# A change to a kernel

A Trainium2 kernel in Tile for eight cores. Each change is traced through the code before it is run; then its result is given, and at the end why.

## The inputs

From the reference program:

~~~python
kernel_name = 'mk_seq_postln_d1_jaxref_r8_22d9c9'
_drawn_inputs = setup_float32
def setup_float32(seed: int=0):
    np.random.seed(seed)
    _w = jnp.asarray
    def _L0_attn_setup():
        import jax, jax.numpy as jnp
        import numpy as np
        B, S, E, H, Dh = (2, 256, 128, 16, 64)
        key = jax.random.key(0)
        ks = jax.random.split(key, 8)
        w = 0.02
        return {'x': jax.random.normal(ks[0], (B, S, E), jnp.float32), 'Wq': jax.random.normal(ks[1], (H, Dh, E), jnp.float32) * w, 'bq': jax.random.normal(ks[2], (H, Dh), jnp.float32) * w, 'Wk': jax.random.normal(ks[3], (H, Dh, E), jnp.float32) * w, 'bk': jax.random.normal(ks[4], (H, Dh), jnp.float32) * w, 'Wv': jax.random.normal(ks[5], (H, Dh, E), jnp.float32) * w, 'bv': jax.random.normal(ks[6], (H, Dh), jnp.float32) * w, 'proj': jax.random.normal(ks[7], (H * Dh, E), jnp.float32) * w}
    _L0_attn_in = _L0_attn_setup()
    def _L0_ffn_setup():
        import jax, jax.numpy as jnp
        import numpy as np
        B, S, H = (2, 128, 128)
        E, I = (16, 64)
        TOP_K = 2
        N_SHARED = 2
        SCALE = 1.0
        IS = I * N_SHARED
        key = jax.random.key(0)
        ks = jax.random.split(key, 8)
        sd = 0.02
        return {'hidden_states': jax.random.normal(ks[0], (B, S, H), jnp.float32), 'gate_w': jax.random.normal(ks[1], (E, H), jnp.float32) * sd, 'w_gate': jax.random.normal(ks[2], (E, H, I), jnp.float32) * sd, 'w_up': jax.random.normal(ks[3], (E, H, I), jnp.float32) * sd, 'w_down': jax.random.normal(ks[4], (E, I, H), jnp.float32) * sd, 'ws_gate': jax.random.normal(ks[5], (H, IS), jnp.float32) * sd, 'ws_up': jax.random.normal(ks[6], (H, IS), jnp.float32) * sd, 'ws_down': jax.random.normal(ks[7], (IS, H), jnp.float32) * sd}
    _L0_ffn_in = _L0_ffn_setup()
    _d = {'L0_attn_x': _L0_attn_in['x'], 'L0_attn_Wq': _L0_attn_in['Wq'], 'L0_attn_bq': _L0_attn_in['bq'], 'L0_attn_Wk': _L0_attn_in['Wk'], 'L0_attn_bk': _L0_attn_in['bk'], 'L0_attn_Wv': _L0_attn_in['Wv'], 'L0_attn_bv': _L0_attn_in['bv'], 'L0_attn_proj': _L0_attn_in['proj'], 'L0_ffn_gate_w': _L0_ffn_in['gate_w'], 'L0_ffn_w_gate': _L0_ffn_in['w_gate'], 'L0_ffn_w_up': _L0_ffn_in['w_up'], 'L0_ffn_w_down': _L0_ffn_in['w_down'], 'L0_ffn_ws_gate': _L0_ffn_in['ws_gate'], 'L0_ffn_ws_up': _L0_ffn_in['ws_up'], 'L0_ffn_ws_down': _L0_ffn_in['ws_down']}
    _x0 = _d['L0_attn_x']
    _d['L0_attn_x'] = jax.random.normal(jax.random.fold_in(jax.random.key(0), 1), (4, 1024, 128), dtype=_x0.dtype)
    del _x0
    return _d
def setup_float32(seed=0):
    import zlib
    import numpy as np
    out = dict(_drawn_inputs(seed))
    spreads = {}
    factors = {'L0_attn_Wq': 8.0,
     'L0_attn_bq': 8.0,
     'L0_attn_Wk': 8.0,
     'L0_attn_bk': 8.0,
     'L0_attn_Wv': 8.0,
     'L0_attn_bv': 8.0,
     'L0_attn_proj': 8.0,
     'L0_ffn_gate_w': 8.0,
     'L0_ffn_w_gate': 8.0,
     'L0_ffn_w_up': 8.0,
     'L0_ffn_w_down': 8.0,
     'L0_ffn_ws_gate': 8.0,
     'L0_ffn_ws_up': 8.0,
     'L0_ffn_ws_down': 8.0}
    for name, (base, spread) in spreads.items():
        noise = np.random.default_rng([zlib.crc32(name.encode()), seed]).standard_normal(out[name].shape)
        drawn = base * np.exp(spread * noise) if base else spread * noise
        out[name] = jnp.asarray(drawn.astype(out[name].dtype))
    for name, factor in factors.items():
        out[name] = (out[name] * factor).astype(out[name].dtype)
    return out
def setup_inputs():
    return {k: jnp.asarray(v).astype(jnp.bfloat16) for k, v in setup_float32(0).items()}
~~~

## The kernel

This version passes the check below.

~~~python
import numpy as np
import concourse.bass as bass
import concourse.tile as tile
from concourse import mybir
F32 = mybir.dt.float32
BF = mybir.dt.bfloat16
ALU = mybir.AluOpType
ACTF = mybir.ActivationFunctionType
def input_shard_spec():
    return {
        "L0_attn_x": (("core_a", "core_b"), None, None),
        "L0_attn_Wq": ("hbm", None, None),
        "L0_attn_Wk": ("hbm", None, None),
        "L0_attn_Wv": ("hbm", None, None),
        "L0_attn_bq": ("hbm", None),
        "L0_attn_bv": ("hbm", None),
    }
def kernel(tc, ins, outs):
    nc = tc.nc
    out = outs[0]
    x = ins["L0_attn_x"]
    sel_np = np.zeros((128, 9, 128), np.float32)
    for c in range(8):
        sel_np[c, c, 0:64] = 1.0
        sel_np[8 + c, c, 64:128] = 1.0
    sel_np[16, 8, :] = 1.0
    sel_dr = nc.inline_tensor(sel_np, name="sel_c")
    with (
        tc.tile_pool(name="const", bufs=1) as cp,
        tc.tile_pool(name="work", bufs=2) as wp,
        tc.tile_pool(name="pp", bufs=6) as pp,
        tc.psum_pool(name="ps_s", bufs=3) as ps_s,
        tc.psum_pool(name="ps_o", bufs=2) as ps_o,
        tc.psum_pool(name="ps_m", bufs=3) as ps_m,
        tc.manual_schedule(engines={mybir.EngineType.PE, mybir.EngineType.Activation}),
    ):
        x_sb = cp.tile([128, 4, 2, 128], BF, name="x_sb")
        wq = cp.tile([64, 8, 128], BF, name="wq")
        wk = cp.tile([64, 8, 128], BF, name="wk")
        wv = cp.tile([128, 4, 128], BF, name="wv")
        bq = cp.tile([64, 8], BF, name="bq")
        bv = cp.tile([128, 4], BF, name="bv")
        ident_f = cp.tile([128, 128], F32, name="ident_f")
        ident = cp.tile([128, 128], BF, name="ident")
        xres = cp.tile([128, 4, 128], BF, name="xres")
        xres4 = cp.tile([64, 128], BF, name="xres4")
        projd = cp.tile([128, 16, 128], BF, name="projd")
        gw = cp.tile([16, 128], BF, name="gw")
        wg = cp.tile([128, 9, 128], BF, name="wg")
        wu = cp.tile([128, 9, 128], BF, name="wu")
        wd = cp.tile([128, 9, 128], BF, name="wd")
        sel = cp.tile([128, 9, 128], BF, name="sel")
        V = cp.tile([128, 8, 8, 66], BF, name="V")
        gwT = cp.tile([128, 16], BF, name="gwT")
        G = cp.tile([128, 8, 1024], BF, name="G")
        zT1 = cp.tile([64, 2, 16, 64], BF, name="zT1")
        bv1 = cp.tile([64, 2], BF, name="bv1")
        zT = cp.tile([128, 4, 16, 64], BF, name="zT")
        rl = cp.tile([128, 8, 8], F32, name="rl")
        mhalf = cp.tile([128, 1], F32, name="mhalf")
        ces = [cp.tile([128, 128], BF, name=f"ce{i}") for i in range(2)]
        xv = x[0].rearrange("(c p j) e -> p c j e", p=128, j=2)
        wqv = ins["L0_attn_Wq"].rearrange("h d e -> d h e")
        wkv = ins["L0_attn_Wk"].rearrange("h d e -> d h e")
        nc.sync.dma_start(out=x_sb[:, 0:2], in_=xv[:, 0:2])
        nc.sync.dma_start(out=wq[:, 0:4], in_=wqv[:, 0:4])
        nc.sync.dma_start(out=wk[:, 0:4], in_=wkv[:, 0:4])
        nc.sync.dma_start(out=x_sb[:, 2:4], in_=xv[:, 2:4])
        nc.sync.dma_start(out=bq[:], in_=ins["L0_attn_bq"].rearrange("h d -> d h"))
        nc.sync.dma_start(out=wk[:, 4:8], in_=wkv[:, 4:8])
        nc.sync.dma_start(
            out=wv[:], in_=ins["L0_attn_Wv"].rearrange("(c two) d e -> (two d) c e", two=2)
        )
        nc.sync.dma_start(out=wq[:, 4:8], in_=wqv[:, 4:8])
        nc.gpsimd.memset(ident_f[:], 1.0)
        nc.gpsimd.affine_select(
            out=ident[:], in_=ident_f[:], pattern=[[-1, 128]], compare_op=ALU.is_equal,
            fill=0.0, base=0, channel_multiplier=1,
        )
        nc.gpsimd.memset(mhalf[:], -0.5)
        for t in ces:
            nc.gpsimd.memset(t[:], 0.0)
            nc.gpsimd.memset(t[:, 16:17], 0.5)
        nc.sync.dma_start(
            out=bv[:], in_=ins["L0_attn_bv"].rearrange("(c two) d -> (two d) c", two=2)
        )
        nc.sync.dma_start(out=bv1[:], in_=ins["L0_attn_bv"][6:8, :].rearrange("h d -> d h"))
        pid = nc.sync.partition_id()
        hh = pid % 2
        nc.sync.dma_start(
            out=xres[:], in_=x[0][bass.ds(hh * 512, 512), :].rearrange("(k p) e -> p k e", p=128)
        )
        pr = ins["L0_attn_proj"].rearrange("(r d) e -> d r e", d=64)
        nc.sync.dma_start(
            out=xres4[:], in_=x[0][bass.ds(hh * 512 + 448, 64), :]
        )
        nc.sync.dma_start(out=projd[0:64], in_=pr)
        nc.sync.dma_start(out=projd[64:128], in_=pr)
        gwv = ins["L0_ffn_gate_w"].rearrange("(c two) h -> two c h", two=2)
        for e2 in range(2):
            nc.sync.dma_start(out=gw[8 * e2 : 8 * e2 + 8, :], in_=gwv[e2])
        for t, a, s in ((wg, "w_gate", "ws_gate"), (wu, "w_up", "ws_up")):
            nc.sync.dma_start(
                out=t[:, 0:8, :].rearrange("h c (e i) -> h (c e) i", e=2),
                in_=ins["L0_ffn_" + a].rearrange("e h i -> h e i"),
            )
            nc.sync.dma_start(out=t[:, 8, :], in_=ins["L0_ffn_" + s][:, :])
        nc.sync.dma_start(
            out=wd[:, 0:8, :],
            in_=ins["L0_ffn_w_down"].rearrange("(c two) i h -> (two i) c h", two=2),
        )
        nc.sync.dma_start(out=wd[:, 8, :], in_=ins["L0_ffn_ws_down"][:, :])
        nc.gpsimd.dma_start(out=sel[:], in_=sel_dr[:, :, :])
        xT = cp.tile([128, 1024], BF, name="xT")
        A = cp.tile([128, 8, 128], BF, name="A")
        gb = cp.tile([128, 8], BF, name="gb")
        wvT = cp.tile([128, 512], BF, name="wvT")
        def do_xT(half):
            xt_ps = ps_m.tile([128, 512], BF, tag="m", name="xt_ps")
            for k in range(4):
                nc.tensor.transpose(
                    xt_ps[:, k * 128 : (k + 1) * 128], x_sb[:, 2 * half + k // 2, k % 2, :], ident[:]
                )
            nc.vector.tensor_copy(
                xT[:, half * 512 : half * 512 + 512].rearrange("e (c p j) -> e c j p", c=2, j=2),
                xt_ps[:].rearrange("e (c j p) -> e c j p", c=2, j=2),
            )
        def do_A(half):
            a_ps = ps_m.tile([128, 2, 128], F32, tag="m", name="a_ps")
            for j in range(2):
                h = half * 2 + j
                nc.tensor.matmul(a_ps[:, j, :], wq[:, h, :], wk[:, h, :], start=True, stop=True)
            nc.scalar.copy(A[:, 2 * half : 2 * half + 2, :], a_ps[:])
        def do_gb():
            gb_ps = ps_m.tile([128, 8], F32, tag="m", name="gb_ps")
            for h in range(8):
                nc.tensor.matmul(
                    gb_ps[:, h : h + 1], wk[:, h, :], bq[:, h : h + 1], start=True, stop=True
                )
            nc.vector.tensor_copy(gb[:], gb_ps[:])
        def do_wvT():
            wv_ps = ps_m.tile([128, 512], BF, tag="m", name="wv_ps")
            for c in range(4):
                nc.tensor.transpose(wv_ps[:, c * 128 : (c + 1) * 128], wv[:, c, :], ident[:])
            nc.vector.tensor_copy(wvT[:], wv_ps[:])
        def do_gwT():
            gw_ps = ps_m.tile([128, 16], BF, tag="m", name="gw_ps")
            nc.tensor.transpose(gw_ps[:], gw[:], ident[0:16, 0:16])
            nc.vector.tensor_copy(gwT[:], gw_ps[:])
        def do_G(h, hf):
            g_ps = ps_m.tile([128, 512], F32, tag="m", name="g_ps")
            nc.tensor.matmul(
                g_ps[:], A[:, h, :], xT[:, hf * 512 : (hf + 1) * 512], start=True, stop=True
            )
            nc.scalar.copy(G[:, h, hf * 512 : (hf + 1) * 512], g_ps[:])
        def do_c(half):
            c_ps = ps_m.tile([128, 4, 8], F32, tag="m", name="c_ps")
            for k in range(4):
                kt = 4 * half + k
                nc.tensor.matmul(
                    c_ps[:, k, :], xT[:, kt * 128 : (kt + 1) * 128], gb[:], start=True, stop=True
                )
            nc.scalar.activation(
                V[:, 4 * half : 4 * half + 4, :, 64], c_ps[:], ACTF.Exp, scale=0.125
            )
        def do_V(kt):
            v_ps = ps_m.tile([128, 8, 64], F32, tag="m", name="v_ps")
            nc.tensor.matmul(v_ps[:], xT[:, kt * 128 : (kt + 1) * 128], wvT[:], start=True, stop=True)
            nc.vector.tensor_tensor(
                V[:, kt, :, 0:64], v_ps[:], V[:, kt, :, 64:65].to_broadcast([128, 8, 64]), op=ALU.mult
            )
        blocks = [(st, kt) for st in range(8) for kt in range(st + 1)]
        units = [
            ((2 * p, 2 * p + 1), 2 * p + a, blocks[4 * g : 4 * g + 4])
            for p in range(3) for g in range(9) for a in range(2)
        ] + [((h,), h, blocks[4 * g : 4 * g + 4]) for h in (6, 7) for g in range(9)]
        pts = {}
        otile = {}
        pending = []
        cur = [0]
        zt_left = {}
        done = {}
        def qk(i):
            _, h, bl = units[i]
            s_ps = ps_s.tile([128, 512], F32, tag="s", name="s_ps")
            for j, (st, kt) in enumerate(bl):
                nc.tensor.matmul(
                    s_ps[:, j * 128 : (j + 1) * 128],
                    xT[:, kt * 128 : (kt + 1) * 128],
                    G[:, h, st * 128 : (st + 1) * 128],
                    start=True, stop=True,
                )
            pt = pp.tile([128, 512], BF, tag="p", name="pt")
            nc.scalar.activation(pt[:], s_ps[:], ACTF.Exp, scale=0.125)
            for j, (st, kt) in enumerate(bl):
                if st == kt:
                    sl = pt[:, j * 128 : (j + 1) * 128]
                    nc.gpsimd.affine_select(
                        out=sl, in_=sl, pattern=[[1, 128]], compare_op=ALU.is_ge,
                        fill=0.0, base=0, channel_multiplier=-1,
                    )
            pts[i] = pt
        def pv(i):
            hs, h, bl = units[i]
            a = hs.index(h)
            na = len(hs)
            pt = pts.pop(i)
            for j, (st, kt) in enumerate(bl):
                q = st // 2
                first = a == 0 and st % 2 == 0 and kt == 0
                last = a == na - 1 and st % 2 == 1 and kt == st
                if first:
                    otile[hs, q] = ps_o.tile([128, 2, na, 65], F32, tag="o", name="o_ps")
                nc.tensor.matmul(
                    otile[hs, q][:, st % 2, a, :],
                    pt[:, j * 128 : (j + 1) * 128],
                    V[:, kt, h, 0:65],
                    start=first, stop=last, skip_group_check=True,
                )
                if last:
                    finish(hs, q)
        def finish(hs, q):
            na = len(hs)
            h0 = hs[0]
            o_ps = otile.pop((hs, q))
            r = rl[:, 2 * q : 2 * q + 2, h0 : h0 + na]
            nc.vector.reciprocal(r, o_ps[:, :, :, 64])
            z = wp.tile([128, 2, na, 64], BF, name=f"z{na}", bufs=4)
            nc.vector.tensor_tensor(
                z[:], o_ps[:, :, :, 0:64],
                r.unsqueeze(3).to_broadcast([128, 2, na, 64]), op=ALU.mult,
            )
            w = 64 * na
            bvs = bv[:, h0 // 2 : h0 // 2 + 1] if na == 2 else bv1[:, h0 - 6 : h0 - 5]
            def tr():
                zt_ps = ps_m.tile([w, 256], BF, tag="m", name="zt_ps")
                for s in range(2):
                    nc.tensor.transpose(
                        zt_ps[:, s * 128 : (s + 1) * 128],
                        z[:, s, :, :].rearrange("p a d -> p (a d)"), ident[:],
                    )
                dst = zT[:, h0 // 2] if na == 2 else zT1[:, h0 - 6]
                nc.vector.tensor_scalar(
                    dst[:, :, 16 * q : 16 * q + 16].rearrange("q r i -> q i r"),
                    zt_ps[:].rearrange("q (i r) -> q i r", r=16),
                    bvs, 0.125, op0=ALU.add, op1=ALU.mult,
                )
                zt_left[hs] = zt_left.get(hs, 4) - 1
                if zt_left[hs] == 0:
                    done["zt", hs] = cur[0]
            pending.append((cur[0] + 3, tr))
        def layernorm_coef(src, n):
            st6 = wp.tile([n, 6], F32, name=f"st6_{n}")
            mv = wp.tile([n, 2], F32, name=f"mv{n}")
            ve = wp.tile([n, 1], F32, name=f"ve{n}")
            rstd = wp.tile([n, 1], F32, name=f"rstd{n}")
            nc.vector.bn_stats(st6[:], src)
            nc.vector.bn_aggr(mv[:], st6[:])
            nc.vector.tensor_scalar_add(ve[:], mv[:, 1:2], 1e-5)
            nc.gpsimd.tensor_tensor(rstd[:], ve[:], mhalf[0:n, :], op=ALU.pow)
            return mv, rstd
        class Moe:
            def __init__(self, t, hs):
                self.t, self.hs = t, hs
                self.n = n = 64 * len(hs)
                self.nc4 = 512 // n
                self.hp = wp.tile([n, 128], F32, name=f"hp{n}")
                self.m3 = wp.tile([128, 9, n], BF, name=f"m3_{n}")
                self.m2 = {}
                self.th = {}
                self.gp = {}
            def y(self):
                na, n = len(self.hs), self.n
                y_ps = [ps_m.tile([128, 128], F32, tag="m", name="y_ps") for _ in range(na)]
                for r in range(16):
                    for a in range(na):
                        sl = slice(64 * a, 64 * a + 64)
                        src = zT[sl, self.hs[0] // 2, r, :] if na == 2 else zT1[:, self.hs[0] - 6, r, :]
                        nc.tensor.matmul(
                            y_ps[a][sl, :], src, projd[sl, r, :], start=(r == 0), stop=(r == 15)
                        )
                for a in range(na):
                    sl = slice(64 * a, 64 * a + 64)
                    res = xres4[:] if self.hs == (7,) else xres[sl, self.hs[0] // 2, :]
                    nc.vector.tensor_tensor(self.hp[sl, :], y_ps[a][sl, :], res, op=ALU.add)
                mv, rstd = layernorm_coef(self.hp[:], n)
                self.hb = wp.tile([n, 128], BF, name=f"hb{n}")
                nc.vector.tensor_scalar(
                    self.hb[:], self.hp[:], mv[:, 0:1], rstd[:], op0=ALU.subtract, op1=ALU.mult
                )
                self.h = wp.tile([n, 128], F32, name=f"h{n}")
                nc.gpsimd.tensor_scalar(
                    self.h[:], self.hp[:], mv[:, 0:1], rstd[:], op0=ALU.subtract, op1=ALU.mult
                )
            def ht(self):
                n = self.n
                ht_ps = ps_m.tile([128, n], BF, tag="m", name="ht_ps")
                nc.tensor.transpose(ht_ps[:], self.hb[:], ident[0:n, 0:n])
                self.hT = wp.tile([128, n], BF, name=f"hT{n}")
                nc.vector.tensor_copy(self.hT[:], ht_ps[:])
            def lg(self):
                n = self.n
                lg = ps_m.tile([n, 16], F32, tag="m", name="lg")
                nc.tensor.matmul(lg[:], self.hT[:], gwT[:], start=True, stop=True)
                m8 = wp.tile([n, 8], F32, name=f"m8_{n}")
                nc.vector.max(m8[:], lg[:])
                nm = wp.tile([n, 1], F32, name=f"nm{n}")
                nc.vector.tensor_scalar_mul(nm[:], m8[:, 0:1], -1.0)
                ex = wp.tile([n, 16], F32, name=f"ex{n}")
                ssum = wp.tile([n, 1], F32, name=f"ssum{n}")
                nc.scalar.activation(ex[:], lg[:], ACTF.Exp, bias=nm[:], accum_out=ssum[:])
                msk = wp.tile([n, 16], F32, name=f"msk{n}")
                nc.vector.scalar_tensor_tensor(
                    msk[:], lg[:], m8[:, 1:2], ex[:], op0=ALU.is_ge, op1=ALU.mult
                )
                rs = wp.tile([n, 1], F32, name=f"rs{n}")
                nc.vector.reciprocal(rs[:], ssum[:])
                self.ce = ces[self.t % 2]
                nc.vector.tensor_scalar(
                    self.ce[0:n, 0:16], msk[:], rs[:], 0.5, op0=ALU.mult, op1=ALU.mult
                )
            def ct(self):
                n = self.n
                ct_ps = ps_m.tile([128, n], BF, tag="m", name="ct_ps")
                nc.tensor.transpose(ct_ps[:], self.ce[0:n, :], ident[0:n, 0:n])
                self.cT = wp.tile([128, n], BF, name=f"cT{n}")
                nc.vector.tensor_copy(self.cT[:], ct_ps[:])
            def g(self, k):
                n, m = self.n, self.nc4
                self.gp[k] = ps_m.tile([128, m, n], F32, tag="m", name="gp")
                for j in range(m):
                    nc.tensor.matmul(self.gp[k][:, j, :], wg[:, m * k + j, :], self.hT[:], start=True, stop=True)
                self.th[k] = wp.tile([128, m, n], F32, name=f"th{n}")
                nc.scalar.activation(self.th[k][:], self.gp[k][:], ACTF.Tanh, scale=0.5)
            def u(self, k):
                n, m = self.n, self.nc4
                up = ps_m.tile([128, m, n], F32, tag="m", name="up")
                for j in range(m):
                    nc.tensor.matmul(up[:, j, :], wu[:, m * k + j, :], self.hT[:], start=True, stop=True)
                m1 = wp.tile([128, m, n], BF, name=f"m1_{n}")
                nc.vector.scalar_tensor_tensor(
                    m1[:], self.th[k][:], 1.0, self.gp[k][:], op0=ALU.add, op1=ALU.mult
                )
                self.m2[k] = wp.tile([128, m, n], BF, name=f"m2_{n}_{k}")
                nc.vector.tensor_tensor(self.m2[k][:], m1[:], up[:], op=ALU.mult)
            def cb(self, k):
                n, m = self.n, self.nc4
                cb = ps_m.tile([128, m, n], F32, tag="m", name="cb")
                for j in range(m):
                    nc.tensor.matmul(cb[:, j, :], sel[:, m * k + j, :], self.cT[:], start=True, stop=True)
                nc.vector.tensor_tensor(
                    self.m3[:, m * k : m * k + m, :], self.m2[k][:], cb[:], op=ALU.mult
                )
            def gu8(self):
                n = self.n
                gp = ps_m.tile([128, 2, n], F32, tag="m", name="gu8")
                nc.tensor.matmul(gp[:, 0, :], wg[:, 8, :], self.hT[:], start=True, stop=True)
                nc.tensor.matmul(gp[:, 1, :], wu[:, 8, :], self.hT[:], start=True, stop=True)
                th = wp.tile([128, n], F32, name=f"th8_{n}")
                nc.scalar.activation(th[:], gp[:, 0, :], ACTF.Tanh, scale=0.5)
                m1 = wp.tile([128, n], BF, name=f"m18_{n}")
                nc.vector.scalar_tensor_tensor(m1[:], th[:], 1.0, gp[:, 0, :], op0=ALU.add, op1=ALU.mult)
                nc.vector.scalar_tensor_tensor(
                    self.m3[:, 8, :], m1[:], 0.5, gp[:, 1, :], op0=ALU.mult, op1=ALU.mult
                )
            def f(self):
                n = self.n
                f_ps = ps_m.tile([n, 128], F32, tag="m", name="f_ps")
                order = [8] + list(range(8))
                for k, c in enumerate(order):
                    nc.tensor.matmul(f_ps[:], self.m3[:, c, :], wd[:, c, :], start=(k == 0), stop=(k == 8))
                o2 = wp.tile([n, 128], F32, name=f"o2_{n}")
                nc.vector.tensor_tensor(o2[:], f_ps[:], self.h[:], op=ALU.add)
                mv2, rstd2 = layernorm_coef(o2[:], n)
                outsb = cp.tile([n, 128], BF, name=f"outsb{self.t}")
                nc.vector.tensor_scalar(
                    outsb[:], o2[:], mv2[:, 0:1], rstd2[:], op0=ALU.subtract, op1=ALU.mult
                )
                recv = cp.tile([n, 8, 128], BF, name=f"recv{self.t}")
                with tc.collective(
                    replica_groups=[list(range(8))], shared_outs=[recv[:]], sems=1
                ) as cc:
                    (rs_,) = cc.sems
                    inc = cc.remote_dma_broadcast_einops(
                        recv[:], outsb[:], remote_sem=rs_, repeat="R p f -> S p R f"
                    )
                    cc.wait_inc(rs_, inc, acquire=[recv[:]])
                ov = out.rearrange("b s e -> (b s) e").rearrange("(r t) e -> t r e", r=8)
                r0 = 64 * self.hs[0]
                nc.sync.dma_start(out=ov[r0 : r0 + n], in_=recv[:])
        do_xT(0)
        do_A(0)
        do_xT(1)
        do_G(0, 0)
        do_G(1, 0)
        do_A(1)
        do_gb()
        slots = {}
        def at(i, fn, *args):
            slots.setdefault(i, []).append((fn, args))
        for kt, k in ((2, 0), (3, 2), (4, 4), (5, 6), (6, 9), (7, 11)):
            at(k, do_V, kt)
        at(0, do_G, 0, 1)
        at(1, do_G, 1, 1)
        at(5, do_A, 2)
        at(6, do_A, 3)
        for i, h, hf in (
            (8, 2, 0), (10, 2, 1), (12, 3, 0), (13, 3, 1),
            (20, 4, 0), (23, 4, 1), (24, 5, 0), (25, 5, 1),
            (38, 6, 0), (41, 6, 1), (45, 7, 0), (47, 7, 1),
        ):
            at(i, do_G, h, hf)
        at(15, do_gwT)
        jobs = []
        TILES = [(0, 1), (2, 3), (4, 5), (6,), (7,)]
        for t, hs in enumerate(TILES):
            J = lambda name, deps, cost, *args, t=t: jobs.append(
                ((t, name, *args), name, args, t, [((d if d[0] == "zt" else (t, *d)), lag) for d, lag in deps], cost)
            )
            J("y", [(("zt", hs), 2)], 1.2)
            J("ht", [(("y",), 6)], 0.1)
            J("lg", [(("ht",), 2)], 0.1)
            ks = range(2 if len(hs) == 2 else 1)
            for k in ks:
                J("g", [(("ht",), 2)] + ([(("u", k - 1), 2)] if k else []), 0.3, k)
                J("u", [(("g", k), 1)], 0.3, k)
            J("gu8", [(("u", ks[-1]), 1)], 0.15)
            J("ct", [(("lg",), 5)], 0.1)
            for k in ks:
                J("cb", [(("ct",), 2), (("u", k), 2)] + ([(("cb", k - 1), 1)] if k else []), 0.3, k)
            J("f", [(("cb", ks[-1]), 3), (("gu8",), 3)], 0.6)
        moes = {}
        def run_job(job):
            key, name, args, t, deps, cost = job
            if t not in moes:
                moes[t] = Moe(t, TILES[t])
            getattr(moes[t], name)(*args)
            done[key] = cur[0]
            jobs.remove(job)
        N = len(units)
        qk(0)
        do_wvT()
        qk(1)
        do_c(0)
        do_c(1)
        do_V(0)
        qk(2)
        do_V(1)
        for i in range(N):
            cur[0] = i
            if i + 3 < N:
                qk(i + 3)
            budget = 0.35
            while pending and pending[0][0] <= i:
                pending.pop(0)[1]()
                budget -= 0.15
            for fn, args in slots.get(i, []):
                fn(*args)
                budget -= 0.2
            for job in list(jobs):
                if budget > 0 and all(d in done and done[d] + lag <= i for d, lag in job[4]):
                    run_job(job)
                    budget -= job[5]
            pv(i)
        for _, fn in pending:
            fn()
        while jobs:
            for job in list(jobs):
                if all(d in done for d, lag in job[4]):
                    run_job(job)
~~~

## The check

Each version is built for the chip and then run in the instruction-level simulator with its race detector on. The run must end, and the outputs must be finite and agree with the reference within bounds. A version can fail by a data race, a semaphore race, a deadlock, NaN or inf, wrong values, a read of memory that it has not written, or a refusal by the build. The simulator fills memory that was never written with NaN and refuses most reads of bytes that still belong to an earlier tile. Tile gives a tile its slot at its first write; tiles of one tag take their slots in the order in which the code first writes them, while other ready work may be reordered; a deadlock over slots is found when the kernel is built.

## Change 1, to the kernel above

~~~diff
--- before.py
+++ after.py
@@ -32,7 +32,7 @@
         tc.psum_pool(name="ps_s", bufs=3) as ps_s,
         tc.psum_pool(name="ps_o", bufs=2) as ps_o,
         tc.psum_pool(name="ps_m", bufs=3) as ps_m,
-        tc.manual_schedule(engines={mybir.EngineType.PE, mybir.EngineType.Activation}),
+        tc.manual_schedule(engines={mybir.EngineType.PE, mybir.EngineType.Activation, mybir.EngineType.DVE}),
     ):
         x_sb = cp.tile([128, 4, 2, 128], BF, name="x_sb")
         wq = cp.tile([64, 8, 128], BF, name="wq")
@@ -279,11 +279,17 @@
                         nc.tensor.matmul(
                             y_ps[a][sl, :], src, projd[sl, r, :], start=(r == 0), stop=(r == 15)
                         )
+                self.y_ps = y_ps
+            def hp_(self):
+                na, n, y_ps = len(self.hs), self.n, self.y_ps
                 for a in range(na):
                     sl = slice(64 * a, 64 * a + 64)
                     res = xres4[:] if self.hs == (7,) else xres[sl, self.hs[0] // 2, :]
                     nc.vector.tensor_tensor(self.hp[sl, :], y_ps[a][sl, :], res, op=ALU.add)
-                mv, rstd = layernorm_coef(self.hp[:], n)
+                self.c1 = layernorm_coef(self.hp[:], n)
+            def hb_(self):
+                n = self.n
+                mv, rstd = self.c1
                 self.hb = wp.tile([n, 128], BF, name=f"hb{n}")
                 nc.vector.tensor_scalar(
                     self.hb[:], self.hp[:], mv[:, 0:1], rstd[:], op0=ALU.subtract, op1=ALU.mult
@@ -296,19 +302,33 @@
                 n = self.n
                 ht_ps = ps_m.tile([128, n], BF, tag="m", name="ht_ps")
                 nc.tensor.transpose(ht_ps[:], self.hb[:], ident[0:n, 0:n])
-                self.hT = wp.tile([128, n], BF, name=f"hT{n}")
-                nc.vector.tensor_copy(self.hT[:], ht_ps[:])
+                self.ht_ps = ht_ps
+            def htc(self):
+                self.hT = wp.tile([128, self.n], BF, name=f"hT{self.n}")
+                nc.vector.tensor_copy(self.hT[:], self.ht_ps[:])
             def lg(self):
                 n = self.n
                 lg = ps_m.tile([n, 16], F32, tag="m", name="lg")
                 nc.tensor.matmul(lg[:], self.hT[:], gwT[:], start=True, stop=True)
+                self.lgp = lg
+            def lgm(self):
+                n, lg = self.n, self.lgp
+                lgs = wp.tile([n, 16], F32, name=f"lgs{n}")
+                nc.vector.tensor_copy(lgs[:], lg[:])
+                self.lgp = lg = lgs
                 m8 = wp.tile([n, 8], F32, name=f"m8_{n}")
                 nc.vector.max(m8[:], lg[:])
                 nm = wp.tile([n, 1], F32, name=f"nm{n}")
                 nc.vector.tensor_scalar_mul(nm[:], m8[:, 0:1], -1.0)
+                self.m8, self.nm = m8, nm
+            def lge(self):
+                n, lg, nm = self.n, self.lgp, self.nm
                 ex = wp.tile([n, 16], F32, name=f"ex{n}")
                 ssum = wp.tile([n, 1], F32, name=f"ssum{n}")
                 nc.scalar.activation(ex[:], lg[:], ACTF.Exp, bias=nm[:], accum_out=ssum[:])
+                self.ex, self.ssum = ex, ssum
+            def lgc(self):
+                n, lg, m8, ex, ssum = self.n, self.lgp, self.m8, self.ex, self.ssum
                 msk = wp.tile([n, 16], F32, name=f"msk{n}")
                 nc.vector.scalar_tensor_tensor(
                     msk[:], lg[:], m8[:, 1:2], ex[:], op0=ALU.is_ge, op1=ALU.mult
@@ -323,8 +343,10 @@
                 n = self.n
                 ct_ps = ps_m.tile([128, n], BF, tag="m", name="ct_ps")
                 nc.tensor.transpose(ct_ps[:], self.ce[0:n, :], ident[0:n, 0:n])
-                self.cT = wp.tile([128, n], BF, name=f"cT{n}")
-                nc.vector.tensor_copy(self.cT[:], ct_ps[:])
+                self.ct_ps = ct_ps
+            def ctc(self):
+                self.cT = wp.tile([128, self.n], BF, name=f"cT{self.n}")
+                nc.vector.tensor_copy(self.cT[:], self.ct_ps[:])
             def g(self, k):
                 n, m = self.n, self.nc4
                 self.gp[k] = ps_m.tile([128, m, n], F32, tag="m", name="gp")
@@ -337,6 +359,9 @@
                 up = ps_m.tile([128, m, n], F32, tag="m", name="up")
                 for j in range(m):
                     nc.tensor.matmul(up[:, j, :], wu[:, m * k + j, :], self.hT[:], start=True, stop=True)
+                self.up = up
+            def m12(self, k):
+                n, m, up = self.n, self.nc4, self.up
                 m1 = wp.tile([128, m, n], BF, name=f"m1_{n}")
                 nc.vector.scalar_tensor_tensor(
                     m1[:], self.th[k][:], 1.0, self.gp[k][:], op0=ALU.add, op1=ALU.mult
@@ -348,6 +373,9 @@
                 cb = ps_m.tile([128, m, n], F32, tag="m", name="cb")
                 for j in range(m):
                     nc.tensor.matmul(cb[:, j, :], sel[:, m * k + j, :], self.cT[:], start=True, stop=True)
+                self.cbp = cb
+            def m3_(self, k):
+                m, cb = self.nc4, self.cbp
                 nc.vector.tensor_tensor(
                     self.m3[:, m * k : m * k + m, :], self.m2[k][:], cb[:], op=ALU.mult
                 )
@@ -358,6 +386,9 @@
                 nc.tensor.matmul(gp[:, 1, :], wu[:, 8, :], self.hT[:], start=True, stop=True)
                 th = wp.tile([128, n], F32, name=f"th8_{n}")
                 nc.scalar.activation(th[:], gp[:, 0, :], ACTF.Tanh, scale=0.5)
+                self.gp8, self.th8 = gp, th
+            def m8_(self):
+                n, gp, th = self.n, self.gp8, self.th8
                 m1 = wp.tile([128, n], BF, name=f"m18_{n}")
                 nc.vector.scalar_tensor_tensor(m1[:], th[:], 1.0, gp[:, 0, :], op0=ALU.add, op1=ALU.mult)
                 nc.vector.scalar_tensor_tensor(
@@ -369,9 +400,15 @@
                 order = [8] + list(range(8))
                 for k, c in enumerate(order):
                     nc.tensor.matmul(f_ps[:], self.m3[:, c, :], wd[:, c, :], start=(k == 0), stop=(k == 8))
+                self.f_ps = f_ps
+            def o2_(self):
+                n, f_ps = self.n, self.f_ps
                 o2 = wp.tile([n, 128], F32, name=f"o2_{n}")
                 nc.vector.tensor_tensor(o2[:], f_ps[:], self.h[:], op=ALU.add)
-                mv2, rstd2 = layernorm_coef(o2[:], n)
+                self.o2, self.c2 = o2, layernorm_coef(o2[:], n)
+            def fin(self):
+                n, o2 = self.n, self.o2
+                mv2, rstd2 = self.c2
                 outsb = cp.tile([n, 128], BF, name=f"outsb{self.t}")
                 nc.vector.tensor_scalar(
                     outsb[:], o2[:], mv2[:, 0:1], rstd2[:], op0=ALU.subtract, op1=ALU.mult
@@ -417,24 +454,43 @@
             J = lambda name, deps, cost, *args, t=t: jobs.append(
                 ((t, name, *args), name, args, t, [((d if d[0] == "zt" else (t, *d)), lag) for d, lag in deps], cost)
             )
+            ks = range(2 if len(hs) == 2 else 1)
+            kl = ks[-1]
             J("y", [(("zt", hs), 2)], 1.2)
-            J("ht", [(("y",), 6)], 0.1)
-            J("lg", [(("ht",), 2)], 0.1)
-            ks = range(2 if len(hs) == 2 else 1)
+            J("hp_", [(("y",), 2)], 0)
+            J("hb_", [(("hp_",), 3)], 0)
+            J("ht", [(("hb_",), 1)], 0.1)
+            J("htc", [(("ht",), 1)], 0)
+            J("lg", [(("htc",), 1)], 0.1)
+            J("lgm", [(("lg",), 1)], 0)
+            J("lge", [(("lgm",), 1)], 0)
+            J("lgc", [(("lge",), 2)], 0)
+            J("ct", [(("lgc",), 1)], 0.1)
+            J("ctc", [(("ct",), 1)], 0)
             for k in ks:
-                J("g", [(("ht",), 2)] + ([(("u", k - 1), 2)] if k else []), 0.3, k)
+                J("g", [(("htc",), 1)] + ([(("m12", k - 1), 0)] if k else []), 0.3, k)
                 J("u", [(("g", k), 1)], 0.3, k)
-            J("gu8", [(("u", ks[-1]), 1)], 0.15)
-            J("ct", [(("lg",), 5)], 0.1)
+                J("m12", [(("u", k), 1), (("g", k), 2)], 0, k)
+            J("gu8", [(("m12", kl), 0)], 0.15)
+            J("m8_", [(("gu8",), 2)], 0)
             for k in ks:
-                J("cb", [(("ct",), 2), (("u", k), 2)] + ([(("cb", k - 1), 1)] if k else []), 0.3, k)
-            J("f", [(("cb", ks[-1]), 3), (("gu8",), 3)], 0.6)
+                J("cb", [(("ctc",), 1), (("m12", k), 1)] + ([(("m3_", k - 1), 0)] if k else []), 0.3, k)
+                J("m3_", [(("cb", k), 1)], 0, k)
+            J("f", [(("m3_", kl), 1), (("m8_",), 1)], 0.6)
+            J("o2_", [(("f",), 1)], 0)
+            J("fin", [(("o2_",), 3)], 0)
         moes = {}
+        TAKE = {"ht": 1, "lg": 1, "g": 1, "u": 1, "ct": 1, "gu8": 1, "cb": 1, "f": 1}
+        GIVE = {"htc": 1, "lgm": 1, "m12": 2, "ctc": 1, "m8_": 1, "m3_": 1, "o2_": 1}
+        held = [0]
         def run_job(job):
             key, name, args, t, deps, cost = job
             if t not in moes:
                 moes[t] = Moe(t, TILES[t])
             getattr(moes[t], name)(*args)
+            na = len(TILES[t])
+            held[0] += TAKE.get(name, 0) - GIVE.get(name, 0)
+            held[0] += na if name == "y" else -na if name == "hp_" else 0
             done[key] = cur[0]
             jobs.remove(job)
         N = len(units)
@@ -446,25 +502,28 @@
         do_V(0)
         qk(2)
         do_V(1)
-        for i in range(N):
+        for i in range(N + 200):
             cur[0] = i
             if i + 3 < N:
                 qk(i + 3)
-            budget = 0.35
+            budget = 0.35 if i < N else 2.0
             while pending and pending[0][0] <= i:
                 pending.pop(0)[1]()
                 budget -= 0.15
             for fn, args in slots.get(i, []):
                 fn(*args)
                 budget -= 0.2
+            dve = 2
             for job in list(jobs):
-                if budget > 0 and all(d in done and done[d] + lag <= i for d, lag in job[4]):
+                free = job[5] == 0
+                take = len(TILES[job[3]]) if job[1] == "y" else TAKE.get(job[1], 0)
+                if take and held[0] + take > 2:
+                    continue
+                if job[1] == "g" and held[0]:
+                    continue
+                if (budget > 0 or free) and all(d in done and done[d] + lag <= i for d, lag in job[4]):
                     run_job(job)
                     budget -= job[5]
-            pv(i)
-        for _, fn in pending:
-            fn()
-        while jobs:
-            for job in list(jobs):
-                if all(d in done for d, lag in job[4]):
-                    run_job(job)
+            if i < N:
+                pv(i)
+        assert not jobs and not pending
~~~

### Trace

1. The diff, in order.
 - `manual_schedule` gains DVE, so the vector queue keeps code order, as PE and Activation already do.
 - `y` is split into `y`/`hp_`/`hb_`. `ht`, `ct`, `u`, `cb`, `gu8` and `f` each lose their vector part to `htc`, `ctc`, `m12`, `m3_`, `m8_` and `o2_`/`fin`. `lg` becomes `lg`/`lgm`/`lge`/`lgc`, with a new SBUF tile `lgs{n}` ([n,16] F32).
 - The job table gets new dependencies and lags. `TAKE`/`GIVE`/`held` count live `ps_m` tiles of tag "m" (3 slots).
 - The loop runs `N + 200` trips. The drain loops are replaced by `assert not jobs and not pending`.

2. New names. Methods `hp_`, `hb_`, `o2_`, `m3_` and `m8_` sit beside attributes `hp`, `hb`, `o2`, `m3` and `m8`. The logit tile is `lgp`, not `lg`; the `cb` tile is `cbp`. No attribute shadows a method that `getattr(moes[t], name)` calls later. `self.up` is single, but `g(1)` needs `("m12", 0)`, so `u(1)` overwrites it only after `m12(0)` read it. `cbp` is protected by `("m3_", k - 1)`.

3. Operand legality. `lgs` is written by `tensor_copy` from PSUM, then read by `max`, by Exp and by the `is_ge` step. That last step reads `lgs` and `ex`, both in SBUF at partition 0, so the two-quadrant hazard does not arise. The threshold `m8[:, 1:2]` comes from the same F32 copy, so the comparison stays exact. `m12` still has one PSUM tensor per instruction: `gp`, then `up`. That satisfies the Trainium skill's PSUM rule of at most one PSUM tensor input for a vector instruction.

4. Main question: can in-order PE wait for an "m" slot whose last reader stands later on in-order DVE? Transients (`do_G`, `do_V`, `tr`, `do_A`, `do_gwT`) emit their evacuation straight after their matmuls, so each needs one slot free at its point in the code. Jobs may leave tiles live across trips. The guard is `if take and held[0] + take > 2: continue`, hence at most 2 are held and 1 of 3 is left over. Slots come from a pool of free ones, taken at first write, so a long-held `gp` does not stop the third slot from being used again and again.

5. Is the count true? `y` takes `na` and `hp_` gives `na`. `g` takes 1, `u` takes 1 and `m12` gives 2, its two instructions being the last readers of `gp[k]` and `up`. `lg` is returned by `lgm`, because `self.lgp = lg = lgs` moves later reads to SBUF. `gu8` is returned by `m8_` (`gp` columns 0 and 1), `f` by `o2_`. Each count matches the last reader in code.

6. Can the host loop starve and trip the assert? A first `g` runs only with `held[0]` 0, so two tiles never both sit holding `gp`. With `gp` held, one other taker may fill the second place, and each such taker's giver has cost 0 and takes nothing, so `u` gets its turn.

7. First tile by hand. Units: 3·9·2 + 18 = 72. Pair (0,1) finishes q=3 at unit 17, `tr` is due at 20, so `y` is ready at 22; budget 0.35 − 0.15 = 0.2, it runs, held 2. `hp_` 24 (held 0), `hb_` 27, `ht` 28, `htc` 29, `lg` 30, `lgm` 31 and `g(0)` 31. Then `lge` and `u(0)` 32 (held 2), `m12(0)` and `g(1)` 33, `lgc` and `u(1)` 34, `m12(1)` and `gu8` 35, `ct` 36, `ctc` and `m8_` 37. Then `cb(0)` 38, `m3_(0)` and `cb(1)` 39, `m3_(1)` 40.

8. Overlap. Pair (2,3) has its last `tr` at 38, so its `y` can run at 40, after `m3_(1)` brought held to 0. Held 2 then blocks the first tile's `f` at 41 and at 42, where `f` precedes `hp_` in the list; `hp_` gives at 42, `f` runs at 43, `o2_` 44, `fin` 47. A delay, not a lock. The next pair repeats the pattern: `y` near 58, the second tile's `f` near 61.

9. The end. Unit 71 queues its `tr` for 74, inside 272 trips, so `pending` empties. Head 7's `y` is ready at 76 and its chain is some tens of trips, with budget 2.0 after trip 72. The assert has ample room.

10. `work` tags with two buffers, now that DVE cannot reorder. `mv128`/`rstd128`: first tile's second use at 44 while the second tile's first use (42) awaits `hb_` at 45; two live, the 24 one was read at 27. Around 60 to 65 again two are live. `h128` lives from `hb_` to `o2_`: the third tile writes near 63, the first tile's was read at 44. `th128` is rewritten only after earlier `m12` calls. `z2` has 4 buffers, finishes at units 1, 5, 11, 17, 19, and each transpose is emitted about 3 trips later, so at most two await `tr`.

11. `ces[self.t % 2]` is a fixed buffer, so a late `ct` would read the wrong tile's weights. Tiles 2 and 4 share `ces[0]`. Tile 2's `ct` comes near 72 to 75, being early in the list; tile 4's `lgc` cannot come before 76 + 12 = 88. Tile 0's `ct` is at 36, tile 2's `lgc` near 70. Tile 1's `ct` is near 54, tile 3's `lgc` at 79 or later. Order holds.

12. Pool is not manual. `rstd` waits for `ve`, and `hb_` or `fin` follow by data dependence. The masks need only Exp. Pool waits on nothing that stands behind its own consumer, so no cycle closes there. `ps_o` is unchanged: `reciprocal` and the multiply stay in `finish`, within `pv`, ahead of any third live tile.

13. Prologue on in-order DVE: the `xT` copies, `gb`, `wvT`, then `do_V(0)`, which needs V column 64 from `do_c(0)`, emitted before it. Each producer stands earlier on its queue.

14. Collectives: `outsb` and `recv` are per-tile in `const`, and the job order depends only on constants, so all cores issue alike. How the collective places its waits is not in the printed lines; its body is unchanged.

15. Weighing. No race, since Tile still makes the waits. The riskiest new access is a transient's first write to an "m" slot while `gp` and `up` are held; it is closed by `held[0] + take > 2`, with a free-slot pool. Residual risk: a deadlock over slots if allocation were stricter than that. The forecast is a pass.

Verdict before the run: it passes the check (chance of passing: 83 in 100).

### Result

The version passed the check.

## Why change 1 passed

A near version deadlocked:

~~~text
concourse.bass_interp.DeadlockException: Deadlock detected!
Tile zt_ps_832 (needed by I-833, InstMatmult from kernel.py::238) is waiting for a slot of tag 'm' of pool 'ps_m' (bufs=3); all of that tag's slots are held by gp_792, lg_790, up_815.
If the tiles on a line above must be live at the same time, raise bufs= for their tag or give some of them another tag.
Core 0, ins I-834, InstMatmult from kernel.py::238 deadlocked waiting for instruction I-833, InstMatmult from kernel.py::238 to start in instruction I-834
Core 0, ins I-835, InstTensorScalarPtr from kernel.py::243 deadlocked waiting for instruction I-833, InstMatmult from kernel.py::238 to complete in instruction I-835
[cut]
~~~

From that version to this one:

~~~diff
--- before.py
+++ after.py
@@ -314,4 +314,7 @@
             def lgm(self):
                 n, lg = self.n, self.lgp
+                lgs = wp.tile([n, 16], F32, name=f"lgs{n}")
+                nc.vector.tensor_copy(lgs[:], lg[:])
+                self.lgp = lg = lgs
                 m8 = wp.tile([n, 8], F32, name=f"m8_{n}")
                 nc.vector.max(m8[:], lg[:])
@@ -478,4 +481,7 @@
             J("fin", [(("o2_",), 3)], 0)
         moes = {}
+        TAKE = {"ht": 1, "lg": 1, "g": 1, "u": 1, "ct": 1, "gu8": 1, "cb": 1, "f": 1}
+        GIVE = {"htc": 1, "lgm": 1, "m12": 2, "ctc": 1, "m8_": 1, "m3_": 1, "o2_": 1}
+        held = [0]
         def run_job(job):
             key, name, args, t, deps, cost = job
@@ -483,4 +489,7 @@
                 moes[t] = Moe(t, TILES[t])
             getattr(moes[t], name)(*args)
+            na = len(TILES[t])
+            held[0] += TAKE.get(name, 0) - GIVE.get(name, 0)
+            held[0] += na if name == "y" else -na if name == "hp_" else 0
             done[key] = cur[0]
             jobs.remove(job)
@@ -508,4 +517,9 @@
             for job in list(jobs):
                 free = job[5] == 0
+                take = len(TILES[job[3]]) if job[1] == "y" else TAKE.get(job[1], 0)
+                if take and held[0] + take > 2:
+                    continue
+                if job[1] == "g" and held[0]:
+                    continue
                 if (budget > 0 or free) and all(d in done and done[d] + lag <= i for d, lag in job[4]):
                     run_job(job)
~~~

It holds because in-order PE never reaches a transient `ps_m` tile with all three "m" slots held by job tiles whose last readers stand later on DVE, now also in order. The line is `if take and held[0] + take > 2: continue`. The count is honest because `nc.vector.tensor_copy(lgs[:], lg[:])` with `self.lgp = lg = lgs` makes `lgm` the last reader of the PSUM logits, so `"lgm": 1` in `GIVE` is true.

The near version lacks both. There `lg` stays live until `lgc`, and `g` and `u` may open beside it. Its message lists exactly those three, `gp_792`, `lg_790`, `up_815`, with `zt_ps_832` waiting. The evacuation I-835 waits for I-833. `m12` and `lgc`, which would free the slots, stand after I-835 on DVE: a cycle. Recounted by hand, this is likely the first tile at trip 32, where `tr` is emitted before that trip's `m12` (trip not run). In the passing version `lg` takes trip 30, and `if job[1] == "g" and held[0]` holds `g` back to trip 31, after `lgm`.

The deciding rule, from the message and the code: a tag's slot frees only after its holder's last access, here a read on DVE, and an in-order queue cannot skip to that access. The base kernel let DVE be reordered and evacuated most of these tiles beside their matmuls.

On a chip. No chip run of this version is shown, and a pass in the simulator leaves that open.

The trace in hindsight. The forecast was right. Steps 4 and 5 decided it: at most two held, and each `GIVE` at the true last reader.

Step 7, "Then `cb(0)` 38", is false: at trip 38 a `tr` and `do_G(6, 0)` use up 0.35, so the budget is not above 0. `cb(0)` runs at 39, `m3_(0)` and `cb(1)` at 40, `m3_(1)` at 41.

Step 8, "its `y` can run at 40", is false: 41. `f` is blocked at 42 and 43, `hp_` gives at 43, `f` runs at 44, `o2_` 45, `fin` 48. Step 10's "second use at 44" is therefore 45, with the other tile's first use at 43 and `hb_` at 46. Step 10's "the first tile's was read at 44" is likewise 45, since `o2_` is the reader of `h128`. No conclusion changes.

The result settles step 15's doubt about slot allocation, at the build, and step 14's unseen collective waits, for the simulator only.

To carry over. When an engine is put in code order and evacuations are moved away from their matmuls, count the PSUM tiles of each tag live at every transient allocation, up to each tile's true last access. Check that any hand-kept counter releases at that access and leaves the transient a slot.
